# Whole kernel, first version: LayerNorm, causal attention and top-4 sigmoid-routed experts over 16 batch rows, hand-synchronised on five engines

A Trainium2 kernel in raw Bass, reviewed for correctness before it was run.

## The reference

~~~python
import numpy as np
import jax
import jax.numpy as jnp
def _softmax(x, axis=-1):
    return jax.nn.softmax(x, axis=axis)
def _gelu(x):
    return jax.nn.gelu(x, approximate=True)
def _silu(x):
    return jax.nn.silu(x)
def _sigmoid(x):
    return jax.nn.sigmoid(x)
def _layernorm(x, axis=-1, eps=1e-05):
    m = jnp.mean(x, axis=axis, keepdims=True)
    v = jnp.var(x, axis=axis, keepdims=True)
    return (x - m) / jnp.sqrt(v + eps)
def _scatter_add(tgt, idx, src, axis=0):
    return tgt.at[idx].add(src)
def _segment_sum(src, seg, n):
    return jax.ops.segment_sum(src, seg, n)
kernel_name = 'mk_prb_d1_jaxref_r4_de97dd'
def setup_inputs(seed: int=0):
    np.random.seed(seed)
    _w = jnp.asarray
    def _L0_attn_setup():
        import jax, jax.numpy as jnp
        import numpy as np
        D_IN = 256
        D_OUT = 256
        key = jax.random.key(seed)
        kx, kq, kk, kv = jax.random.split(key, 4)
        B, S = (4, 512)
        scale = 1.0 / np.sqrt(D_IN)
        return {'x': jax.random.normal(kx, (B, S, D_IN), dtype=jnp.float32), 'Wq': jax.random.normal(kq, (D_IN, D_OUT), dtype=jnp.float32) * scale, 'Wk': jax.random.normal(kk, (D_IN, D_OUT), dtype=jnp.float32) * scale, 'Wv': jax.random.normal(kv, (D_IN, D_OUT), dtype=jnp.float32) * scale}
    _L0_attn_in = _L0_attn_setup()
    def _L0_ffn_setup():
        import jax, jax.numpy as jnp
        import numpy as np
        DMODEL = 256
        N_EXPERTS = 16
        EXPERT_SIZE = 64
        K = 4
        key = jax.random.key(seed)
        k1, k2, k3, k4 = jax.random.split(key, 4)
        std_sel = 1.0 / np.sqrt(DMODEL)
        std_val = 1.0 / np.sqrt(N_EXPERTS * EXPERT_SIZE)
        return {'x': jax.random.normal(k1, (4, 512, DMODEL), dtype=jnp.float32), 'expert_sel': jax.random.normal(k2, (N_EXPERTS, DMODEL), dtype=jnp.float32) * std_sel, 'keys': jax.random.normal(k3, (N_EXPERTS, DMODEL, EXPERT_SIZE), dtype=jnp.float32) * std_sel, 'values': jax.random.normal(k4, (N_EXPERTS, EXPERT_SIZE, DMODEL), dtype=jnp.float32) * std_val, 'route_scale': jnp.ones((1,), dtype=jnp.float32)}
    _L0_ffn_in = _L0_ffn_setup()
    _d = {'L0_attn_x': _L0_attn_in['x'], 'L0_attn_Wq': _L0_attn_in['Wq'], 'L0_attn_Wk': _L0_attn_in['Wk'], 'L0_attn_Wv': _L0_attn_in['Wv'], 'L0_ffn_expert_sel': _L0_ffn_in['expert_sel'], 'L0_ffn_keys': _L0_ffn_in['keys'], 'L0_ffn_values': _L0_ffn_in['values'], 'L0_ffn_route_scale': _L0_ffn_in['route_scale']}
    _x0 = _d['L0_attn_x']
    _d['L0_attn_x'] = jax.random.normal(jax.random.fold_in(jax.random.key(seed), 1), (16, 1024, 256), dtype=_x0.dtype)
    del _x0
    return _d
def reference(L0_attn_x, L0_attn_Wq, L0_attn_Wk, L0_attn_Wv, L0_ffn_expert_sel, L0_ffn_keys, L0_ffn_values, L0_ffn_route_scale):
    def _L0_attn_ref(x, Wq, Wk, Wv):
        import jax, jax.numpy as jnp
        import numpy as np
        D_IN = 256
        D_OUT = 256
        q = jnp.einsum('bsd,de->bse', x, Wq)
        k = jnp.einsum('bsd,de->bse', x, Wk)
        v = jnp.einsum('bsd,de->bse', x, Wv)
        S = x.shape[1]
        d_k = k.shape[-1]
        scores = jnp.einsum('bqe,bke->bqk', q, k) / jnp.sqrt(jnp.float32(d_k))
        causal = jnp.tril(jnp.ones((S, S), dtype=bool))
        scores = jnp.where(causal, scores, -jnp.inf)
        weights = jax.nn.softmax(scores, axis=-1)
        return jnp.einsum('bqk,bke->bqe', weights, v)
    def _L0_ffn_ref(x, expert_sel, keys, values, route_scale):
        import jax, jax.numpy as jnp
        import numpy as np
        DMODEL = 256
        N_EXPERTS = 16
        EXPERT_SIZE = 64
        K = 4
        sel_logits = jnp.einsum('btd,ed->bte', x, expert_sel)
        sel_probs = jax.nn.sigmoid(sel_logits)
        _, sel_index = jax.lax.top_k(sel_probs, K)
        sel_val = jnp.take_along_axis(sel_probs, sel_index, axis=-1)
        sel_val = sel_val / jnp.clip(sel_val.sum(-1, keepdims=True), 1e-09)
        sel_val = sel_val * route_scale
        scores_all = jax.nn.relu(jnp.einsum('btd,edh->bteh', x, keys))
        values_all = jnp.einsum('bteh,ehv->btev', scores_all, values)
        sel_idx_exp = sel_index[..., None]
        selected = jnp.take_along_axis(values_all, sel_idx_exp, axis=2)
        out = (selected * sel_val[..., None]).sum(axis=2)
        return out
    x = L0_attn_x
    xn = _layernorm(x, axis=-1)
    x = x + _L0_attn_ref(xn, L0_attn_Wq, L0_attn_Wk, L0_attn_Wv) + _L0_ffn_ref(xn, L0_ffn_expert_sel, L0_ffn_keys, L0_ffn_values, L0_ffn_route_scale)
    return x
_drawn_inputs = setup_inputs
def setup_inputs(seed=0):
    import zlib
    import numpy as np
    out = dict(_drawn_inputs(seed))
    spreads = {}
    factors = {}
    for name, (base, spread) in spreads.items():
        noise = np.random.default_rng([zlib.crc32(name.encode()), seed]).standard_normal(out[name].shape)
        drawn = base * np.exp(spread * noise) if base else spread * noise
        out[name] = jnp.asarray(drawn.astype(out[name].dtype))
    for name, factor in factors.items():
        out[name] = (out[name] * factor).astype(out[name].dtype)
    return out
~~~

## The kernel

A first version; none has passed the check yet.

The kernel folds Wq and Wk into one scaled matrix. It runs the large products as three float32r matmuls on high and low parts, and streams the batch rows through a software pipeline. While one row's attention and expert work runs, the next row is loaded, normalised, transposed and projected. A two-bank PSUM ring carries the transposes and projections, and counting semaphores whose targets come from `Period.at` order all engines. Expert gates go through a DRAM scratch so they can be broadcast over partitions as a multiplier on the hidden activations.

~~~python
from contextlib import ExitStack
import concourse.bass as bass
from concourse import mybir
P = 128
F32 = mybir.dt.float32
F32R = mybir.dt.float32r
ALU = mybir.AluOpType
ACT = mybir.ActivationFunctionType
AX = mybir.AxisListType
NB, S, D = 16, 1024, 256
NE, ES, TOPK = 16, 64, 4
HID = NE * ES
DC = D // P
NT = S // P
HC = HID // P
BLK = 256
NBLK = S // BLK
UPB = HC // 2
NU = NBLK * UPB
VW = D + NE
EPS = 1e-5
BIG = 3.0e38
def ring_jobs(prep, rest):
    jobs = []
    for i in range(NT):
        if prep:
            jobs += [("T", j) for j in T_AT.get(i, [])]
        jobs += [("PT", i, j) for j in range(i // 4 + 1)]
    return jobs + [s for s in rest if s[0] in "VQG"]
T_AT = {6: [0, 1], 7: [2, 3]}
STATS_AT = {2: [0, 1], 3: [2, 3], 4: [4, 5], 5: [6, 7]}
TAIL = ([("V", t) for t in range(4)] + [("U", 9)] + [("V", t) for t in range(4, 8)]
        + [("U", 10), ("U", 11), ("Q", 0), ("U", 12), ("G",), ("Q", 1), ("U", 13), ("U", 14),
           ("U", 15), ("Q", 2), ("Q", 3)])
TAIL_LAST = [("U", u) for u in range(9, NU)]
START_JOBS = ([("T", j) for j in range(4)] + [("V", t) for t in range(NT)]
              + [("Q", j) for j in range(4)] + [("G",)])
JOBS = ring_jobs(True, TAIL)
JOBS_LAST = ring_jobs(False, TAIL_LAST)
N0, N1 = len(START_JOBS), len(JOBS)
UPDATES = [("attn", 0), ("attn", 1), ("attn", 2), ("moe", 0), ("attn", 3), ("attn", 4), ("attn", 5),
           ("attn", 6), ("moe", 1), ("attn", 7), ("moe", 2), ("moe", 3)]
NUPD = len(UPDATES)
class Period:
    def __init__(self, turn, half, last=False):
        self.turn, self.half, self.last = turn, half, last
        self.par = half
        self.jobs = JOBS_LAST if last else JOBS
        self.tail = TAIL_LAST if last else TAIL
    def at(self, each, more):
        return self.turn * (2 * each) + (each * self.half + more)
    def row(self, ahead=0):
        return self.at(1, ahead)
    def bank(self, job):
        return (N0 + N1 * self.half + self.jobs.index(job)) % 2
    def filled(self, job):
        return self.at(N1, N0 + self.jobs.index(job) + 1)
    def rounded(self, job):
        return self.at(N1 - 1, N0 - 1 + self.index_no_gate(job) + 1)
    def index_no_gate(self, job):
        return [j for j in self.jobs if j[0] != "G"].index(job)
    def reusable(self, job):
        return self.at(N1, N0 + self.jobs.index(job) - 1)
    def update(self, u):
        return self.at(NUPD, 1 + UPDATES.index(u) + 1)
class Start(Period):
    def __init__(self):
        self.turn, self.half, self.last, self.par = 0, -1, False, 1
        self.jobs, self.tail = START_JOBS, []
    def at(self, each, more):
        return each * self.half + more
    def bank(self, job):
        return self.jobs.index(job) % 2
    def filled(self, job):
        return self.jobs.index(job) + 1
    def rounded(self, job):
        return self.index_no_gate(job) + 1
    def reusable(self, job):
        return self.jobs.index(job) - 1
def wait_apart(engine, sem, value, set_long_ago):
    if not isinstance(value, int):
        value = engine.snap(value)
    engine.wait_ge(set_long_ago, 1)
    engine.wait_ge(sem, value)
def key_split(i):
    ext = (i + 1) * P
    return (ext, 1) if ext <= 512 else (ext // 2, 2)
def build(nc, x, wqt, wkt, wvs, keys, values, route, ident_in, mask_in, out):
    ctx = ExitStack()
    with ctx:
        def sb(name, shape, dt=F32):
            return ctx.enter_context(nc.sbuf_tensor(name, shape, dt))
        def psum(name, shape):
            return ctx.enter_context(nc.psum_tensor(name, shape, F32))
        def sem(name):
            return ctx.enter_context(nc.semaphore(name))
        a_hi, a_lo = (sb(f"a_{s}", [P, DC, D], F32R) for s in ("hi", "lo"))
        wv_hi, wv_lo = (sb(f"wv_{s}", [P, DC, VW], F32R) for s in ("hi", "lo"))
        up_hi, up_lo = (sb(f"up_{s}", [P, DC, HID], F32R) for s in ("hi", "lo"))
        dn_hi, dn_lo = (sb(f"dn_{s}", [P, HC, D], F32R) for s in ("hi", "lo"))
        xbuf = sb("xbuf", [P, 2, NT, D])
        xn = sb("xn", [P, NT, D])
        xt_hi, xt_lo = (sb(f"xt_{s}", [P, 2, DC, S], F32R) for s in ("hi", "lo"))
        q_hi, q_lo = (sb(f"q_{s}", [P, DC, S], F32R) for s in ("hi", "lo"))
        v_hi, v_lo = (sb(f"v_{s}", [P, NT, D], F32R) for s in ("hi", "lo"))
        prob = sb("prob", [P, S])
        pt_hi, pt_lo = (sb(f"pt_{s}", [P, NT, P], F32R) for s in ("hi", "lo"))
        hid = sb("hid", [P, 2, BLK])
        h_hi, h_lo = (sb(f"h_{s}", [P, 2, 2, BLK], F32R) for s in ("hi", "lo"))
        gates = sb("gates", [P, NBLK, HC, BLK])
        ident = sb("ident", [P, P])
        mask = sb("mask", [P, P])
        stats = sb("stats", [P, NT, 6])
        meanvar = sb("meanvar", [P, NT, 2])
        vareps = sb("vareps", [P, NT])
        minus_half = sb("minus_half", [P, NT])
        rstd = sb("rstd", [P, NT])
        neg_max = sb("neg_max", [P, NT])
        row_sum = sb("row_sum", [P, NT])
        row_inv = sb("row_inv", [P, NT])
        e_logit = sb("e_logit", [P, NT, NE])
        e_plus = sb("e_plus", [P, NT, NE])
        sel_prob = sb("sel_prob", [P, NT, NE + 4])
        top8 = sb("top8", [P, NT, 8])
        others = sb("others", [P, NT, NE + 4])
        chosen = sb("chosen", [P, NT, NE])
        gate_sum = sb("gate_sum", [P, NT])
        gate_max = sb("gate_max", [P, NT])
        gate_inv = sb("gate_inv", [P, NT])
        gate_scale = sb("gate_scale", [P, NT])
        gate_tok = sb("gate_tok", [P, NT, NE])
        gate_t = sb("gate_t", [P, P])
        route_sb = sb("route_sb", [P, 1])
        raw = gates[:].rearrange("p a b c -> p (a b c)")
        cut = [0]
        def stage(n):
            cut[0] += n
            return raw[:, cut[0] - n:cut[0]]
        wqt_raw = stage(DC * D).rearrange("p (c n) -> p c n", c=DC)
        wkt_raw = stage(DC * D).rearrange("p (c n) -> p c n", c=DC)
        a_raw = stage(DC * D)
        wvs_raw = stage(DC * VW)
        up_raw = stage(DC * HID)
        dn_raw = stage(HC * D)
        ps_s = psum("ps_s", [P, 2, 512])
        ps_ring = [psum(f"ps_ring{i}", [P, 512]) for i in range(2)]
        ps_pv = psum("ps_pv", [P, 512])
        ps_acc = psum("ps_acc", [P, 2, D])
        ps_u = [psum(f"ps_u{i}", [P, 2, BLK]) for i in range(2)]
        gate_dram = nc.dram_tensor("gate_scratch", (NE, S), F32, kind="Internal").ap()
        x_in = sem("x_in")
        wq_in = sem("wq_in")
        wv_in = sem("wv_in")
        up_in = sem("up_in")
        dn_in = sem("dn_in")
        const_in = sem("const_in")
        consts_set = sem("consts_set")
        a_full = sem("a_full")
        a_scaled = sem("a_scaled")
        w_hi = sem("w_hi")
        w_lo = sem("w_lo")
        stats_done = sem("stats_done")
        aggr_done = sem("aggr_done")
        var_ready = sem("var_ready")
        rstd_ready = sem("rstd_ready")
        xn_ready = sem("xn_ready")
        ring_full = sem("ring_full")
        ring_hi = sem("ring_hi")
        ring_free = sem("ring_free")
        scores_full = sem("scores_full")
        diag_masked = sem("diag_masked")
        max_ready = sem("max_ready")
        exp_done = sem("exp_done")
        inv_ready = sem("inv_ready")
        pv_full = sem("pv_full")
        up_full = sem("up_full")
        h_ready = sem("h_ready")
        h_high = sem("h_high")
        h_low = sem("h_low")
        acc_full = sem("acc_full")
        x_updates = sem("x_updates")
        choice = sem("choice")
        gates_ready = sem("gates_ready")
        scratch_in = sem("scratch_in")
        gates_in = [sem(f"gates_in{k}") for k in range(NBLK)]
        stored = sem("stored")
        N_CHOICE = 10
        rows = x.rearrange("b (t p) d -> b p t d", p=P)
        out_rows = out.rearrange("b (t p) d -> b p t d", p=P)
        def one_row(view, n):
            return view[bass.ds(n, 1)].rearrange("b p t d -> p (b t) d")
        block = ctx.enter_context(nc.Block())
        def periods(engine, body):
            with engine.Fori(0, NB // 2 - 1) as turn:
                body(Period(turn, 0))
                body(Period(turn, 1))
            body(Period(NB // 2 - 1, 0))
            body(Period(NB // 2 - 1, 1, last=True))
        @block.sync
        def _(sp):
            sp.sem_inc(stored, 1)
            sp.dma_start(xbuf[:, 0], one_row(rows, 0)).then_inc(x_in, 16)
            sp.dma_start(wqt_raw, wqt.rearrange("(c p) n -> p c n", p=P)).then_inc(wq_in, 16)
            sp.dma_start(wkt_raw, wkt.rearrange("(c p) n -> p c n", p=P)).then_inc(wq_in, 16)
            sp.dma_start(ident[:], ident_in).then_inc(const_in, 16)
            sp.dma_start(mask[:], mask_in).then_inc(const_in, 16)
            sp.dma_start(route_sb[:], route.to_broadcast([P, 1])).then_inc(const_in, 16)
            sp.dma_start(wvs_raw.rearrange("p (c n) -> p c n", c=DC),
                         wvs.rearrange("(c p) n -> p c n", p=P)).then_inc(wv_in, 16)
            sp.dma_start(up_raw.rearrange("p (c n) -> p c n", c=DC),
                         keys.rearrange("(c p) n -> p c n", p=P)).then_inc(up_in, 16)
            sp.dma_start(dn_raw.rearrange("p (c n) -> p c n", c=HC),
                         values.rearrange("(c p) n -> p c n", p=P)).then_inc(dn_in, 16)
            def spread_gates(q, k):
                for half in range(2):
                    src = gate_dram.rearrange("(c h) s -> h c s", h=2)[half:half + 1, :,
                                                                       k * BLK:(k + 1) * BLK]
                    sp.dma_start(gates[half * ES:(half + 1) * ES, k],
                                 src.to_broadcast([ES, HC, BLK])).then_inc(gates_in[k], 16)
            def write_gates(q):
                sp.wait_ge(ring_free, q.filled(("G",)))
                for t in range(NT):
                    sp.dma_start(gate_dram[:, t * P:(t + 1) * P],
                                 gate_t[t * NE:(t + 1) * NE, :]).then_inc(scratch_in, 16)
            start = Start()
            write_gates(start)
            sp.wait_ge(w_lo, 4)
            sp.wait_ge(scratch_in, 16 * NT)
            for k in range(NBLK):
                spread_gates(start, k)
            def period(q):
                if not q.last:
                    sp.wait_ge(stored, q.at(16 * NBLK, 1))
                    sp.dma_start(xbuf[:, 1 - q.par], one_row(rows, q.row(1))).then_inc(x_in, 16)
                def store(k):
                    sp.wait_ge(x_updates, q.update(("moe", k)))
                    sp.dma_start(one_row(out_rows, q.row())[:, 2 * k:2 * k + 2],
                                 xbuf[:, q.par, 2 * k:2 * k + 2]).then_inc(stored, 16)
                for k in range(3):
                    store(k)
                if not q.last:
                    for k in range(NBLK):
                        wait_apart(sp, gates_in[k], q.at(32, 32), scratch_in)
                    write_gates(q)
                    sp.wait_ge(scratch_in, q.at(16 * NT, 32 * NT))
                    for k in range(NBLK):
                        sp.wait_ge(h_ready, q.at(NU, 2 + UPB * (k + 1)))
                        spread_gates(q, k)
                store(3)
            periods(sp, period)
            sp.wait_ge(stored, 16 * NBLK * NB + 1)
        @block.gpsimd
        def _(pool):
            def normalise(q):
                n = q.at(1, 2)
                pool.wait_ge(var_ready, n)
                nc.gpsimd.tensor_tensor(rstd[:], vareps[:], minus_half[:], ALU.pow).then_inc(rstd_ready, 1)
                wait_apart(pool, rstd_ready, n, consts_set)
                for t in range(NT):
                    nc.gpsimd.tensor_scalar(xn[:, t], xbuf[:, 1 - q.par, t], meanvar[:, t, 0:1],
                                            rstd[:, t:t + 1], ALU.subtract, ALU.mult).then_inc(xn_ready, 1)
            normalise(Start())
            periods(pool, lambda q: None if q.last else normalise(q))
        @block.scalar
        def _(act):
            act.sem_inc(exp_done, 1)
            def copy(to, of):
                return nc.scalar.activation(to, of, ACT.Copy)
            act.wait_ge(a_full, 1)
            nc.scalar.activation(a_raw, ps_u[0][:].rearrange("p a b -> p (a b)"), ACT.Copy,
                                 scale=D ** -0.5).then_inc(a_scaled, 1)
            act.wait_ge(a_scaled, 1)
            copy(a_hi[:].rearrange("p a b -> p (a b)"), a_raw).then_inc(w_hi, 1)
            act.wait_ge(wv_in, 16)
            copy(wv_hi[:].rearrange("p a b -> p (a b)"), wvs_raw).then_inc(w_hi, 1)
            def round_job(q, job):
                kind, bank = job[0], ps_ring[q.bank(job)]
                to = 1 - q.par
                act.wait_ge(ring_full, q.filled(job))
                if kind == "T":
                    j = job[1]
                    ins = copy(xt_hi[:, to, :, j * BLK:(j + 1) * BLK],
                               bank[:].rearrange("p (c s) -> p c s", c=DC))
                elif kind == "PT":
                    i, j = job[1:]
                    n = min(4, i + 1 - 4 * j)
                    ins = copy(pt_hi[:, 4 * j:4 * j + n].rearrange("p a b -> p (a b)"), bank[:, 0:n * P])
                elif kind == "V":
                    t = job[1]
                    copy(v_hi[:, t], bank[:, 0:D])
                    ins = nc.scalar.activation(e_logit[:, t], bank[:, D:VW], ACT.Exp, scale=-1.0)
                else:
                    o, s = job[1] % 2, job[1] // 2
                    ins = copy(q_hi[:, o, s * 512:(s + 1) * 512], bank[:])
                ins.then_inc(ring_hi, 1)
            def round_unit(q, u):
                act.wait_ge(h_ready, q.at(NU, 2 + u + 1))
                copy(h_hi[:, u % 2], hid[:]).then_inc(h_high, 1)
            start = Start()
            for job in START_JOBS[:4]:
                round_job(start, job)
            act.wait_ge(up_in, 16)
            copy(up_hi[:].rearrange("p a b -> p (a b)"), up_raw).then_inc(w_hi, 1)
            act.wait_ge(dn_in, 16)
            copy(dn_hi[:].rearrange("p a b -> p (a b)"), dn_raw).then_inc(w_hi, 1)
            for job in START_JOBS[4:]:
                if job[0] != "G":
                    round_job(start, job)
            def period(q):
                for i in range(NT):
                    n, banks = key_split(i)
                    act.wait_ge(max_ready, q.at(NT, i + 1))
                    nc.scalar.activation(prob[:, 0:n * banks].rearrange("p (a b) -> p a b", a=banks),
                                         ps_s[:, 0:banks, 0:n], ACT.Exp, bias=neg_max[:, i:i + 1],
                                         accum_out=row_sum[:, i:i + 1]).then_inc(exp_done, 1)
                    round_unit(q, i)
                    if not q.last:
                        for j in T_AT.get(i, []):
                            round_job(q, ("T", j))
                    for j in range(i // 4 + 1):
                        round_job(q, ("PT", i, j))
                round_unit(q, 8)
                for s in q.tail:
                    if s[0] == "U":
                        round_unit(q, s[1])
                    elif s[0] != "G":
                        round_job(q, s)
            periods(act, period)
        @block.vector
        def _(dve):
            dve.sem_inc(h_ready, 2)
            dve.sem_inc(x_updates, 1)
            nc.vector.memset(minus_half[:], -0.5)
            nc.vector.memset(sel_prob[:, :, NE:NE + 4], -1.0).then_inc(consts_set, 1)
            def statistics(q, tiles):
                dve.wait_ge(x_in, q.at(16, 32))
                for t in tiles:
                    nc.vector.bn_stats(stats[:, t], xbuf[:, 1 - q.par, t]).then_inc(stats_done, 1)
                for t in tiles:
                    wait_apart(dve, stats_done, q.at(NT, NT + t + 1), consts_set)
                    nc.vector.bn_aggr(meanvar[:, t], stats[:, t]).then_inc(aggr_done, 1)
                if NT - 1 in tiles:
                    dve.wait_ge(aggr_done, q.at(NT, 2 * NT))
                    nc.vector.tensor_scalar(vareps[:], meanvar[:, :, 1], EPS, None,
                                            ALU.add).then_inc(var_ready, 1)
            def take_low(q, job):
                kind, bank = job[0], ps_ring[q.bank(job)]
                to = 1 - q.par
                if kind == "G":
                    dve.wait_ge(ring_full, q.filled(job))
                    if not isinstance(q, Start):
                        dve.wait_ge(scratch_in, q.at(16 * NT, 16 * NT))
                    nc.vector.tensor_copy(gate_t[:], bank[:, 0:P]).then_inc(ring_free, 1)
                    return
                dve.wait_ge(ring_hi, q.rounded(job))
                if kind == "T":
                    j = job[1]
                    at = (slice(None), to, slice(None), slice(j * BLK, (j + 1) * BLK))
                    lo, src, hi = xt_lo[at], bank[:].rearrange("p (c s) -> p c s", c=DC), xt_hi[at]
                elif kind == "PT":
                    i, j = job[1:]
                    n = min(4, i + 1 - 4 * j)
                    lo = pt_lo[:, 4 * j:4 * j + n].rearrange("p a b -> p (a b)")
                    hi = pt_hi[:, 4 * j:4 * j + n].rearrange("p a b -> p (a b)")
                    src = bank[:, 0:n * P]
                elif kind == "V":
                    t = job[1]
                    lo, src, hi = v_lo[:, t], bank[:, 0:D], v_hi[:, t]
                else:
                    o, s = job[1] % 2, job[1] // 2
                    at = (slice(None), o, slice(s * 512, (s + 1) * 512))
                    lo, src, hi = q_lo[at], bank[:], q_hi[at]
                nc.vector.tensor_tensor(lo, src, hi.bitcast(F32), ALU.subtract).then_inc(ring_free, 1)
            def gated(q, u):
                k, c = u // UPB, 2 * (u % UPB)
                dve.wait_ge(up_full, q.at(NU, u + 1))
                if u % UPB == 0:
                    dve.wait_ge(gates_in[k], q.at(32, 32))
                nc.vector.scalar_tensor_tensor(
                    out=hid[:].rearrange("p a b -> p (a b)"),
                    in0=ps_u[u % 2][:].rearrange("p a b -> p (a b)"), scalar=0.0,
                    in1=gates[:, k, c:c + 2].rearrange("p a b -> p (a b)"),
                    op0=ALU.max, op1=ALU.mult).then_inc(h_ready, 1)
            def unit_low(q, u):
                dve.wait_ge(h_high, q.at(NU, u + 1))
                nc.vector.tensor_tensor(h_lo[:, u % 2], hid[:], h_hi[:, u % 2].bitcast(F32),
                                        ALU.subtract).then_inc(h_low, 1)
            def add_experts(q, k):
                dve.wait_ge(acc_full, q.at(NBLK, k + 1))
                dve.wait_ge(x_updates, q.update(("moe", k)) - 1)
                xs = xbuf[:, q.par, 2 * k:2 * k + 2]
                nc.vector.tensor_tensor(xs, ps_acc[:], xs, ALU.add).then_inc(x_updates, 1)
            def add_attention(q, i):
                dve.wait_ge(exp_done, q.at(NT, 1 + i + 1))
                nc.vector.reciprocal(row_inv[:, i:i + 1], row_sum[:, i:i + 1]).then_inc(inv_ready, 1)
                dve.wait_ge(inv_ready, q.at(NT, i + 1))
                dve.wait_ge(pv_full, q.at(NT, i + 1))
                dve.wait_ge(x_updates, q.update(("attn", i)) - 1)
                xs = xbuf[:, q.par, i]
                nc.vector.scalar_tensor_tensor(out=xs, in0=ps_pv[:, 0:D], scalar=row_inv[:, i:i + 1],
                                               in1=xs, op0=ALU.mult, op1=ALU.add).then_inc(x_updates, 1)
            def row_max(q, i):
                n, banks = key_split(i)
                dve.wait_ge(scores_full, q.at(NT, i + 1))
                diag = ps_s[:, banks - 1, n - P:n]
                nc.vector.tensor_tensor(diag, diag, mask[:], ALU.min).then_inc(diag_masked, 1)
                dve.wait_ge(diag_masked, q.at(NT, i + 1))
                nc.vector.tensor_reduce(neg_max[:, i:i + 1], ps_s[:, 0:banks, 0:n], AX.XY, ALU.max,
                                        negate=True).then_inc(max_ready, 1)
            def choose(q, part):
                done = [0 if part == 0 else 3]
                def link(ins):
                    done[0] += 1
                    ins.then_inc(choice, 1)
                    wait_apart(dve, choice, q.at(N_CHOICE, N_CHOICE + done[0]), consts_set)
                if part == 0:
                    link(nc.vector.tensor_scalar(e_plus[:], e_logit[:], 1.0, None, ALU.add))
                    link(nc.vector.reciprocal(sel_prob[:, :, 0:NE], e_plus[:]))
                    for t in range(NT):
                        ins = nc.vector.max(top8[:, t], sel_prob[:, t, 0:NE])
                    link(ins)
                    return
                link(nc.vector.memset(top8[:, :, TOPK:8], -1.0))
                for t in range(NT):
                    ins = nc.vector.match_replace(out=others[:, t], in_to_replace=top8[:, t],
                                                  in_values=sel_prob[:, t], imm_value=0.0)
                link(ins)
                link(nc.vector.tensor_tensor(chosen[:], sel_prob[:, :, 0:NE], others[:, :, 0:NE],
                                             ALU.subtract))
                link(nc.vector.tensor_reduce(gate_sum[:], chosen[:], AX.X, ALU.add))
                link(nc.vector.tensor_scalar(gate_max[:], gate_sum[:], 1e-9, None, ALU.max))
                link(nc.vector.reciprocal(gate_inv[:], gate_max[:]))
                link(nc.vector.tensor_scalar(gate_scale[:], gate_inv[:], route_sb[:, 0:1], None, ALU.mult))
                nc.vector.tensor_tensor(gate_tok[:], chosen[:],
                                        gate_scale[:].unsqueeze(2).to_broadcast([P, NT, NE]),
                                        ALU.mult).then_inc(gates_ready, 1)
            def weight_low(n, lo, src, hi):
                dve.wait_ge(w_hi, n)
                nc.vector.tensor_tensor(lo, src, hi.bitcast(F32), ALU.subtract).then_inc(w_lo, 1)
            start = Start()
            statistics(start, range(NT))
            flat = lambda a: a[:].rearrange("p a b -> p (a b)")
            weight_low(1, flat(a_lo), a_raw, flat(a_hi))
            weight_low(2, flat(wv_lo), wvs_raw, flat(wv_hi))
            for job in START_JOBS[:4]:
                take_low(start, job)
            weight_low(3, flat(up_lo), up_raw, flat(up_hi))
            weight_low(4, flat(dn_lo), dn_raw, flat(dn_hi))
            dve.wait_ge(const_in, 48)
            dve.wait_ge(consts_set, 1)
            for job in START_JOBS[4:]:
                if job == ("G",):
                    choose(start, 0)
                    choose(start, 1)
                take_low(start, job)
            def period(q):
                for i in range(NT):
                    row_max(q, i)
                    gated(q, i)
                    if not q.last and i in STATS_AT:
                        statistics(q, STATS_AT[i])
                    unit_low(q, i)
                    if i == 4:
                        add_experts(q, 0)
                    if not q.last:
                        for j in T_AT.get(i, []):
                            take_low(q, ("T", j))
                    if i:
                        add_attention(q, i - 1)
                    for j in range(i // 4 + 1):
                        take_low(q, ("PT", i, j))
                gated(q, 8)
                unit_low(q, 8)
                add_experts(q, 1)
                add_attention(q, 7)
                for s in q.tail:
                    if s[0] == "U":
                        gated(q, s[1])
                        unit_low(q, s[1])
                        if s[1] == 12:
                            add_experts(q, 2)
                        if not q.last and s[1] in (10, 11):
                            choose(q, s[1] - 10)
                    else:
                        take_low(q, s)
                add_experts(q, 3)
            periods(dve, period)
        @block.tensor
        def _(pe):
            def three(out_ap, pairs):
                n = len(pairs)
                for m, (s_hi, s_lo, m_hi, m_lo) in enumerate(pairs):
                    nc.tensor.matmul(out_ap, s_hi, m_hi, start=(m == 0), stop=False)
                    nc.tensor.matmul(out_ap, s_hi, m_lo, start=False, stop=False)
                    ins = nc.tensor.matmul(out_ap, s_lo, m_hi, start=False, stop=(m == n - 1))
                return ins
            def ring(q, job):
                kind, bank = job[0], ps_ring[q.bank(job)]
                to = 1 - q.par
                if not (isinstance(q, Start) and q.jobs.index(job) < 2):
                    pe.wait_ge(ring_free, q.reusable(job))
                if kind == "T":
                    j = job[1]
                    pe.wait_ge(xn_ready, q.at(NT, NT + 2 * j + 2))
                    for c in range(DC):
                        for t in range(2):
                            ins = nc.tensor.transpose(bank[:, c * BLK + t * P:c * BLK + (t + 1) * P],
                                                      xn[:, 2 * j + t, c * P:(c + 1) * P], ident[:])
                elif kind == "PT":
                    i, j = job[1:]
                    pe.wait_ge(exp_done, q.at(NT, 1 + i + 1))
                    for m in range(min(4, i + 1 - 4 * j)):
                        kt = 4 * j + m
                        ins = nc.tensor.transpose(bank[:, m * P:(m + 1) * P],
                                                  prob[:, kt * P:(kt + 1) * P], ident[:])
                elif kind == "V":
                    t = job[1]
                    if t == 0:
                        pe.wait_ge(ring_free, q.filled(("T", 3)))
                    tok = slice(t * P, (t + 1) * P)
                    ins = three(bank[:, 0:VW], [(xt_hi[:, to, c, tok], xt_lo[:, to, c, tok],
                                                 wv_hi[:, c], wv_lo[:, c]) for c in range(DC)])
                elif kind == "Q":
                    o, s = job[1] % 2, job[1] // 2
                    och, tok = slice(o * P, (o + 1) * P), slice(s * 512, (s + 1) * 512)
                    ins = three(bank[:], [(a_hi[:, c, och], a_lo[:, c, och],
                                           xt_hi[:, to, c, tok], xt_lo[:, to, c, tok]) for c in range(DC)])
                else:
                    pe.wait_ge(gates_ready, q.at(1, 2))
                    ins = nc.tensor.transpose(bank[:, 0:P], gate_tok[:].rearrange("p t e -> p (t e)"),
                                              ident[:])
                ins.then_inc(ring_full, 1)
            def scores(q, i):
                pe.wait_ge(exp_done, q.at(NT, 1 + i))
                n, banks = key_split(i)
                qs = slice(i * P, (i + 1) * P)
                for b in range(banks):
                    ks = slice(b * n, b * n + max(n, 256))
                    ins = three(ps_s[:, b, 0:max(n, 256)],
                                [(q_hi[:, c, qs], q_lo[:, c, qs],
                                  xt_hi[:, q.par, c, ks], xt_lo[:, q.par, c, ks]) for c in range(DC)])
                ins.then_inc(scores_full, 1)
            def attend(q, i):
                pe.wait_ge(ring_free, q.filled(("PT", i, i // 4)))
                pe.wait_ge(x_updates, q.update(("attn", i - 1)) if i else q.at(NUPD, 1))
                three(ps_pv[:, 0:D], [(pt_hi[:, kt], pt_lo[:, kt], v_hi[:, kt], v_lo[:, kt])
                                      for kt in range(i + 1)]).then_inc(pv_full, 1)
            def up(q, u):
                pe.wait_ge(h_ready, q.at(NU, u + 1))
                tok = slice(u // UPB * BLK, (u // UPB + 1) * BLK)
                for m in range(2):
                    hc = 2 * (u % UPB) + m
                    hs = slice(hc * P, (hc + 1) * P)
                    ins = three(ps_u[u % 2][:, m], [(up_hi[:, c, hs], up_lo[:, c, hs],
                                                     xt_hi[:, q.par, c, tok], xt_lo[:, q.par, c, tok])
                                                    for c in range(DC)])
                ins.then_inc(up_full, 1)
            def down(q, u):
                k = u // UPB
                pe.wait_ge(h_low, q.at(NU, u + 1))
                if u % UPB == 0:
                    pe.wait_ge(x_updates, q.update(("moe", k - 1)) if k else q.at(NUPD, 1))
                for m in range(2):
                    hc = 2 * (u % UPB) + m
                    for t in range(2):
                        ts = slice(t * P, (t + 1) * P)
                        first = u % UPB == 0 and m == 0 and t == 0
                        final = u % UPB == UPB - 1 and m == 1
                        hi, lo = h_hi[:, u % 2, m, ts], h_lo[:, u % 2, m, ts]
                        nc.tensor.matmul(ps_acc[:, t], hi, dn_hi[:, hc], start=first, stop=False,
                                         skip_group_check=True)
                        nc.tensor.matmul(ps_acc[:, t], hi, dn_lo[:, hc], start=False, stop=False,
                                         skip_group_check=True)
                        ins = nc.tensor.matmul(ps_acc[:, t], lo, dn_hi[:, hc], start=False, stop=final,
                                               skip_group_check=True)
                if u % UPB == UPB - 1:
                    ins.then_inc(acc_full, 1)
            def unit(q, u):
                up(q, u)
                if u:
                    down(q, u - 1)
            pe.wait_ge(wq_in, 32)
            for o in range(DC):
                for c in range(DC):
                    ins = nc.tensor.matmul(ps_u[0][:, o], wqt_raw[:, c, o * P:(o + 1) * P], wkt_raw[:, c],
                                           start=(c == 0), stop=(c == DC - 1))
            ins.then_inc(a_full, 1)
            pe.wait_ge(const_in, 48)
            start = Start()
            for job in START_JOBS:
                if job == ("V", 0):
                    pe.wait_ge(w_lo, 2)
                ring(start, job)
            pe.wait_ge(w_lo, 4)
            def period(q):
                pe.wait_ge(ring_free, q.at(N1, N0))
                for i in range(NT):
                    scores(q, i)
                    unit(q, i)
                    if not q.last:
                        for j in T_AT.get(i, []):
                            ring(q, ("T", j))
                    if i:
                        attend(q, i - 1)
                    for j in range(i // 4 + 1):
                        ring(q, ("PT", i, j))
                unit(q, 8)
                attend(q, 7)
                for s in q.tail:
                    if s[0] == "U":
                        unit(q, s[1])
                    else:
                        ring(q, s)
                down(q, NU - 1)
            periods(pe, period)
def kernel(**inputs):
    import numpy as np
    import concourse.bacc as bacc
    from concourse.bass_utils import run_bass_kernel_spmd
    def laid(name):
        return np.asarray(inputs[name])
    arrays = {
        "x": laid("L0_attn_x"),
        "wqt": laid("L0_attn_Wq").T,
        "wkt": laid("L0_attn_Wk").T,
        "wvs": np.concatenate([laid("L0_attn_Wv"), laid("L0_ffn_expert_sel").T], axis=1),
        "keys": laid("L0_ffn_keys").transpose(1, 0, 2).reshape(D, HID),
        "values": laid("L0_ffn_values").reshape(HID, D),
        "route": laid("L0_ffn_route_scale").reshape(1, 1),
        "ident": np.eye(P, dtype=np.float32),
        "mask": np.where(np.tri(P, dtype=bool), np.float32(BIG), np.float32(-BIG)),
    }
    arrays = {k: np.ascontiguousarray(a) for k, a in arrays.items()}
    nc = bacc.Bacc("TRN2", target_bir_lowering=False, num_devices=1)
    args = [nc.dram_tensor(f"in_{k}", a.shape, mybir.dt.from_np(a.dtype), kind="ExternalInput").ap()
            for k, a in arrays.items()]
    out = nc.dram_tensor("out_0", (NB, S, D), F32, kind="ExternalOutput").ap()
    build(nc, *args, out)
    r = run_bass_kernel_spmd(nc, [{f"in_{k}": a for k, a in arrays.items()}], core_ids=[0])
    return r.results[0]["out_0"]
~~~

## The check

The check is the build for the chip, then a run in the instruction-level simulator with its race detector on. The run must end, and the outputs must be finite and agree with the reference within bounds. The ways it can end:

A. it passes
B. a data race: two accesses to the same memory (SBUF, PSUM or DRAM) that nothing orders, a PSUM bank conflict among them
C. a semaphore race: a wait that different increments can meet, or an increment or clear that is not ordered with a wait and can change what the wait sees
D. deadlock or hang: instructions wait on each other for ever, whether the build finds the cycle, the simulator stops, or the run times out
E. NaN or inf turns up in an output or on the way
F. wrong values: finite, but they differ from the reference by more than the check allows
G. a read of memory that was never written or still holds another tile's data, or an access out of bounds
H. the build refuses the kernel: no space, an operand or instruction that the hardware rules do not allow, or a check of the builder such as low-precision accumulation
I. the chip stops the program with an error

## The review, before the run

**Space.** The SBUF tensors come to about 188 KiB per partition, under the roughly 208 KiB usable. PSUM is 2+2+1+1+2 = 8 banks. The weight staging inside `gates` needs 6176 of 8192 floats. `spread_gates(start, k)` overwrites it only after `sp.wait_ge(w_lo, 4)`, which follows every staging reader, including PE's first product through `a_full`.

**Ring counts.** N0 = 17 and N1 = 4+12+8+4+1 = 29. Global job g waits `ring_free` ≥ g−1, so job g−2 has left the bank. Bank parity `(N0 + N1 * half + idx) % 2` is right because 2·29 is even. `ring_hi` skips G, giving 16 then 28 per period, and `rounded` matches. PE, ACT and DVE walk T, PT, V, Q, G in the same order, also in the shorter last period. Except for G, which ACT does not read, DVE reads a bank only after ACT's `ring_hi`, so the two never share one.

**Scores, `prob`, `pt`.** PE rewrites `ps_s` after `exp_done` ≥ 8p+1+i. ACT reuses `prob` only after it has waited for `ring_full` of every PT(i). `attend(i-1)` precedes PT(i) on PE, so a new `pt` write cannot overtake its reader. `ps_pv` is guarded by the previous `attn` update.

**Experts.** `h_ready` starts at 2, so `up(u)` waits for gated(u−2). `up(u)` follows `down(u-2)` on PE, which frees `h_hi[u%2]` and `h_lo[u%2]`. DVE waits `h_high` before the next `gated`, so ACT has finished with `hid`. DVE's own read of `hid` in `unit_low` before the next write rests on in-order execution, a write-after-read only.

In `ps_acc`, only the first matmul of a block has `start`. The Trainium skill's PSUM page says this clears the written bits of the whole bank, so the t=1 half overwrites first and then accumulates.

**`x_updates`.** DVE's order is attn 0–2, moe 0, attn 3–6, moe 1, attn 7, moe 2, moe 3, exactly `UPDATES`. Each block's attention tiles are complete before its store. The `xbuf` reload waits for 64p+1 in `stored`, which covers all stores of the previous row.

**Gates.** `choice` has 3+7 = 10 links. `gate_t` is rewritten after `scratch_in` ≥ 128(p+1). The scratch is rewritten after `gates_in[k]` ≥ 32(p+1). `gates[:, k]` is rewritten after unit 4k+3. Waits on semaphores shared by several DMAs use full batch totals. The exception is `wait_apart`'s `scratch_in` ≥ 1, and SP has already observed the full total there.

**Cycles.** The next row's x load is issued at the start of SP's period. Statistics finish at i=5, T starts at i=6, `choose` ends after U11, and G follows U12. `down(4k)` needs moe k−1, which DVE performs after `down(4k-1)`. No loop of waits closes. Trips are 7×2+2 = 16 rows.

**Values.** A = Wq·Wkᵀ/16 is applied on the correct side. The split key range places the diagonal correctly: i=4 gives n=320, and columns 192:320 of bank 1 are keys 512–639. The −3e38 mask stays finite after the bias. The four −1 pads absorb the four unused match slots. Expert 2c+half matches the key layout. A near-tie at the fourth expert could flip one token, with small odds.

**Reads and same-engine hazards.** Columns 128:256 of the first score tile are written but never read, and no unwritten read was found. Dependent DVE and Pool reads have semaphore waits: `diag_masked`, `inv_ready`, `aggr_done`, `rstd_ready`, `choice`.

**Least trusted.** `sp.sem_inc(stored, 1)` mixes a sequencer increment with DMA increments. The skill's DMA page asks for a dedicated semaphore that is 0 at first DMA use. The totals still work: 1, 65, up to 1025, and each wait needs every issued store. `ALU.pow` in a Pool `tensor_tensor` is the next doubt, since only the build can confirm it.

Chances: A 56, B 8, C 8, D 6, E 2, F 6, G 2, H 11, I 1.

Forecast: A

## The result

The version failed with a data race.

~~~text
RaceCondition: Single-core race (core 0)
WRITE(hid) without proper synchronization with prior op READ(hid) which is DVE instruction #192, but this WRITE is only synchronized with DVE instructions through #191.
Prior Instruction I-1643 : DVE TensorTensor wait:S[h_high]>=R[DVE_tmp_1637] out=[dt.float32r@h_lo_set:[[1024, 128], [1, 512]]] in=[dt.float32@hid_set:[[512, 128], [1, 512]], dt.float32@h_hi_set:[[1024, 128], [1, 512]]] op=AluOpType.subtract  update:S[h_low]++1
Current Instruction I-1669 : DVE TensorScalarPtr wait:S[up_full]>=R[DVE_tmp_1666] out=[dt.float32@hid_set:[[512, 128], [1, 512]]] in=[dt.float32@ps_u1_set:[[512, 128], [1, 512]], 0, dt.float32@gates_set+6656:[[8192, 128], [1, 512]]] op0=AluOpType.max reverse0=False op1=AluOpType.mult reverse1=False apply_transpose=False is_tensor_scalar_addr=False is_scalar_tensor_tensor=True is_tensor_tensor_scan=False negate_second_output=False  update:S[h_ready]++1
~~~

## The repair

A later version passed the same check. Against the failing version:

~~~diff
--- before.py
+++ after.py
@@ -77,11 +77,9 @@
         return self.index_no_gate(job) + 1
     def reusable(self, job):
         return self.jobs.index(job) - 1
-def wait_apart(engine, sem, value, set_long_ago):
-    if not isinstance(value, int):
-        value = engine.snap(value)
-    engine.wait_ge(set_long_ago, 1)
+def wait_apart(engine, sem, value, passed):
     engine.wait_ge(sem, value)
+    engine.sem_inc(passed, 1)
 def key_split(i):
     ext = (i + 1) * P
     return (ext, 1) if ext <= 512 else (ext // 2, 2)
@@ -105,7 +103,7 @@
         v_hi, v_lo = (sb(f"v_{s}", [P, NT, D], F32R) for s in ("hi", "lo"))
         prob = sb("prob", [P, S])
         pt_hi, pt_lo = (sb(f"pt_{s}", [P, NT, P], F32R) for s in ("hi", "lo"))
-        hid = sb("hid", [P, 2, BLK])
+        hid = sb("hid", [P, 2, 2, BLK])
         h_hi, h_lo = (sb(f"h_{s}", [P, 2, 2, BLK], F32R) for s in ("hi", "lo"))
         gates = sb("gates", [P, NBLK, HC, BLK])
         ident = sb("ident", [P, P])
@@ -184,6 +182,7 @@
         scratch_in = sem("scratch_in")
         gates_in = [sem(f"gates_in{k}") for k in range(NBLK)]
         stored = sem("stored")
+        passed = sem("passed")
         N_CHOICE = 10
         rows = x.rearrange("b (t p) d -> b p t d", p=P)
         out_rows = out.rearrange("b (t p) d -> b p t d", p=P)
@@ -240,9 +239,9 @@
                     store(k)
                 if not q.last:
                     for k in range(NBLK):
-                        wait_apart(sp, gates_in[k], q.at(32, 32), scratch_in)
+                        wait_apart(sp, gates_in[k], q.at(32, 32), passed)
                     write_gates(q)
-                    sp.wait_ge(scratch_in, q.at(16 * NT, 32 * NT))
+                    wait_apart(sp, scratch_in, q.at(16 * NT, 32 * NT), passed)
                     for k in range(NBLK):
                         sp.wait_ge(h_ready, q.at(NU, 2 + UPB * (k + 1)))
                         spread_gates(q, k)
@@ -255,7 +254,7 @@
                 n = q.at(1, 2)
                 pool.wait_ge(var_ready, n)
                 nc.gpsimd.tensor_tensor(rstd[:], vareps[:], minus_half[:], ALU.pow).then_inc(rstd_ready, 1)
-                wait_apart(pool, rstd_ready, n, consts_set)
+                wait_apart(pool, rstd_ready, n, passed)
                 for t in range(NT):
                     nc.gpsimd.tensor_scalar(xn[:, t], xbuf[:, 1 - q.par, t], meanvar[:, t, 0:1],
                                             rstd[:, t:t + 1], ALU.subtract, ALU.mult).then_inc(xn_ready, 1)
@@ -295,7 +294,7 @@
                 ins.then_inc(ring_hi, 1)
             def round_unit(q, u):
                 act.wait_ge(h_ready, q.at(NU, 2 + u + 1))
-                copy(h_hi[:, u % 2], hid[:]).then_inc(h_high, 1)
+                copy(h_hi[:, u % 2], hid[:, u % 2]).then_inc(h_high, 1)
             start = Start()
             for job in START_JOBS[:4]:
                 round_job(start, job)
@@ -337,7 +336,7 @@
                 for t in tiles:
                     nc.vector.bn_stats(stats[:, t], xbuf[:, 1 - q.par, t]).then_inc(stats_done, 1)
                 for t in tiles:
-                    wait_apart(dve, stats_done, q.at(NT, NT + t + 1), consts_set)
+                    wait_apart(dve, stats_done, q.at(NT, NT + t + 1), passed)
                     nc.vector.bn_aggr(meanvar[:, t], stats[:, t]).then_inc(aggr_done, 1)
                 if NT - 1 in tiles:
                     dve.wait_ge(aggr_done, q.at(NT, 2 * NT))
@@ -377,13 +376,13 @@
                 if u % UPB == 0:
                     dve.wait_ge(gates_in[k], q.at(32, 32))
                 nc.vector.scalar_tensor_tensor(
-                    out=hid[:].rearrange("p a b -> p (a b)"),
+                    out=hid[:, u % 2].rearrange("p a b -> p (a b)"),
                     in0=ps_u[u % 2][:].rearrange("p a b -> p (a b)"), scalar=0.0,
                     in1=gates[:, k, c:c + 2].rearrange("p a b -> p (a b)"),
                     op0=ALU.max, op1=ALU.mult).then_inc(h_ready, 1)
             def unit_low(q, u):
                 dve.wait_ge(h_high, q.at(NU, u + 1))
-                nc.vector.tensor_tensor(h_lo[:, u % 2], hid[:], h_hi[:, u % 2].bitcast(F32),
+                nc.vector.tensor_tensor(h_lo[:, u % 2], hid[:, u % 2], h_hi[:, u % 2].bitcast(F32),
                                         ALU.subtract).then_inc(h_low, 1)
             def add_experts(q, k):
                 dve.wait_ge(acc_full, q.at(NBLK, k + 1))
@@ -412,7 +411,7 @@
                 def link(ins):
                     done[0] += 1
                     ins.then_inc(choice, 1)
-                    wait_apart(dve, choice, q.at(N_CHOICE, N_CHOICE + done[0]), consts_set)
+                    wait_apart(dve, choice, q.at(N_CHOICE, N_CHOICE + done[0]), passed)
                 if part == 0:
                     link(nc.vector.tensor_scalar(e_plus[:], e_logit[:], 1.0, None, ALU.add))
                     link(nc.vector.reciprocal(sel_prob[:, :, 0:NE], e_plus[:]))
~~~

## Which parts matter

Each of these was run through the same check:

- only the part of the repair at lines 108 to 187 (from `hid = sb("hid", [P, 2, BLK])`) of the failing version: was refused by the build ("AssertionError: activation free size mismatch: AP[0] has 512 elements per partition, AP[1] has 1024 elements per partition /   line 196, in periods: body(Period(turn, 0)) /   line 317, in period: round_unit(q, i)")
- only the part of the repair at lines 298 to 298 (from `copy(h_hi[:, u % 2], hid[:]).then_inc(h_high, 1)`) of the failing version: was refused by the build ("AssertionError: activation free size mismatch: AP[0] has 512 elements per partition, AP[1] has 256 elements per partition /   line 195, in periods: body(Period(turn, 0)) /   line 316, in period: round_unit(q, i)")
- the repair without its part at lines 80 to 85 (from `def wait_apart(engine, sem, value, set_long_ago):`) of the failing version: deadlocked ("DeadlockException: Deadlock detected! / simulate(): machine quiescent with 34 timeline(s) still parked — deadlock: /   core 0 I-1083: parked on SemWait { wait: SyncWait { sync_type: semaphore, id: 139, ant_name: Some("passed"), wait_mode: sem_ge_imm, wait_value: Some(1), wait_reg: None }, receive_overhead_ns: 11 }")
- the repair without its part at lines 243 to 258 (from `wait_apart(sp, gates_in[k], q.at(32, 32), scratch_in)`) of the failing version: failed with a semaphore race ("SemaphoreRace: SP (I-6159) waits for semaphore $133 scratch_in >= 256, which can be met part-way through SP (I-143) (incremented it to 148), SP (I-144) (incremented it to 164), SP (I-145) (incremented it to 180), SP (I-146) (incremented it to 196), SP (I-147) (incremented it to 212), SP (I-148) (incremented it to 228), SP (I-149) (incremented it to 244), SP (I-150) (incremented it to 260): on hardware the wait may pass before all of it has landed.")
- the repair without its part at lines 298 to 298 (from `copy(h_hi[:, u % 2], hid[:]).then_inc(h_high, 1)`) of the failing version: was refused by the build ("AssertionError: activation free size mismatch: AP[0] has 512 elements per partition, AP[1] has 1024 elements per partition /   line 194, in periods: body(Period(turn, 0)) /   line 315, in period: round_unit(q, i)")
- the repair without its part at lines 340 to 380 (from `wait_apart(dve, stats_done, q.at(NT, NT + t + 1), consts_set)`) of the failing version: was refused by the build ("ValueError: Input dims and shape must have the same length. input_dims = [["p"], ["a"], ["b"]], input_shape = [128, 2, 2, 256] /   line 486, in _: periods(dve, period) /   line 194, in periods: body(Period(turn, 0))")

## Why

The fault is the single-buffered `hid = sb("hid", [P, 2, BLK])`. The DVE reads it in `unit_low(q, u)` and rewrites it in `gated(q, u + 1)`. Before that write, `gated` waits only on `up_full`, and also on `gates_in` when `u % UPB == 0`. For the pair in the message, neither wait proves that the DVE's own earlier read has completed.

**Which units the message names.** The write reads `ps_u1_set` and `gates_set+6656`. Since 6656 = 3·2048 + 2·256, this is k = 3 and c = 2, which is unit 13. The read writes `h_lo_set` with no offset, so its unit is even. It is unit 12.

The numbers agree with a count of DVE compute instructions:

- The start has 65: 2 memsets, 17 for statistics, 4 weight lows, 4 T, 8 V, 4 Q, 25 in `choose` and 1 G.
- The i loop of the first period adds 80, reaching 145.
- The tail up to the low part of Q 0 adds 45, reaching 190.
- `gated(12)` is therefore #191 and `unit_low(12)` is #192, in the first half of the first turn.

**What the DVE knows when it reaches `gated(13)`:**

- `unit_low(12)` waited on `h_high`, which proves `gated(12)`, #191.
- `add_experts(q, 2)` waited on `acc_full` from `down(11)`, which proves only `unit_low(11)`.
- G traces back to `gates_ready`, #189. Q 1 traces back through the PE to the `ring_free` of Q 0, #190, and through ACT's `h_ready` wait in `round_unit` for unit 12 to `gated(12)`, #191.
- `up(13)` waited for `h_ready` at 14, which is `gated(11)`.

The PE first learns of `unit_low(12)` in `down(12)`, and `unit` issues `up(q, u)` before `down(q, u - 1)`. The best proof is therefore #191, as the message says.

**Why earlier units passed.** A later DVE result happened to be awaited between the read and the next write. It was `diag_masked` in `row_max` for units 1 to 7 (nothing had read `hid` before the first unit 0), and `inv_ready` before units 8 and 9. Before unit 10 it was the ring chain through V 4 and V 6, and before 11 and 12 the `choice` links. By the same reasoning 13→14 and 14→15 in an ordinary tail are exposed, and so are the back-to-back units of `TAIL_LAST` (not run).

**What removes it.** The cure is `hid = sb("hid", [P, 2, 2, BLK])` with `hid[:, u % 2]` in `round_unit`, `gated` and `unit_low`. `gated(u)` now overwrites what `unit_low(u - 2)` read. On the PE `up(u)` follows `down(u - 2)`, which waited on that read's `h_low`, so `up_full` carries the proof. The same chain holds across periods, because `down(q, NU - 1)` ends each one. This is real ordering by semaphores and does not merely quiet the checker.

**What the part runs show.** The edits to `hid` stand or fall together: the part with the declarations alone, the ACT line alone, the repair without the ACT line, and the repair without the part that holds `gated`'s write were each refused for mismatched shapes.

The `wait_apart` edits order nothing between `unit_low` and `gated(13)`. The two runs that bear on them show half-applied mixtures:

- The old helper given `passed` waits at 1 on a semaphore that nothing increments, hence the deadlock.
- The new helper given `scratch_in` adds four stray increments. The count starts at 128 + 4 = 132 and climbs to 148 and so on to 260, so a wait for 256 can be met before the eight DMAs have all landed.

Neither run convicts the original helper. No run applied all the `hid` edits with `wait_apart` left untouched, so the evidence does not settle whether the helper change was also needed to pass.

## On a chip

Probably harmless, but this is not established. The Trainium skill's PSUM page calls the VectorE queue strict FIFO, and in the reported pair three DVE instructions lie between the read and the write. In the exposed back-to-back pairs, such as 13→14, none does. The stale-data hazard measured between instructions on its VectorE page is a read after a write, and nothing shown measures an overwrite of bytes that an earlier DVE instruction is still reading.

## The review in hindsight

The review found the exact pair and dismissed it: "DVE's own read of `hid` in `unit_low` before the next write rests on in-order execution, a write-after-read only." It assumed that program order on one engine satisfies the race detector, and it did not look for a semaphore that proves the read complete. It gave B only 8.

The code showed the gap. `gated(13)` waits on `up_full` alone, and `unit` issues `up(q, u)` before `down(q, u - 1)`, the only place where `h_low` is awaited. Of all the waits before `gated(13)`, the best proof is of `gated(12)`, through the `h_high` wait in `unit_low(12)`, one instruction short of the read.

The kernel also waits on the DVE's own semaphores elsewhere, such as `diag_masked` and `inv_ready`. The review listed those waits but did not ask why this pair had none. Its neighbouring statements, that `h_high` frees `hid` from ACT and that `up(u)` waits for gated(u−2), were correct.

## What to carry to other kernels

In a hand-synchronised kernel, give every overwrite of a buffer a semaphore chain (or, on the same engine, an explicit drain) that proves every earlier reader complete, even when reader and writer are on the same engine. The detector here did not accept program order for a write after a read. Trace the chain for every unit, the tail included: waits meant for something else can cover most iterations and leave one bare. A second buffer helps only if some wait or explicit drain before the overwrite proves the readers from two units back complete; here `up_full` does so for the DVE's own read.
